# A change to a kernel

A Trainium2 kernel in raw Bass. Each change is traced through the code before it is run; then its result is given, and at the end why.

## The inputs

From the reference program:

~~~python
kernel_name = 'mk_prb_d1_jaxref_r8_58ccf2'
_drawn_inputs = setup_inputs
def setup_inputs(seed: int=0):
    np.random.seed(seed)
    _w = jnp.asarray
    def _L0_attn_setup():
        import jax, jax.numpy as jnp
        import numpy as np
        B, S, D = (2, 256, 256)
        N_HEADS, N_KV_HEADS = (16, 4)
        HEAD_DIM = D // N_HEADS
        def _apply_rope(xh, positions):
            Dh = xh.shape[-1]
            half = Dh // 2
            freqs = 1.0 / 10000.0 ** (jnp.arange(half, dtype=jnp.float32) / half)
            angles = positions[:, None].astype(jnp.float32) * freqs[None, :]
            cos, sin = (jnp.cos(angles), jnp.sin(angles))
            xp = xh.reshape(*xh.shape[:-1], half, 2)
            x0, x1 = (xp[..., 0], xp[..., 1])
            r0 = x0 * cos - x1 * sin
            r1 = x0 * sin + x1 * cos
            return jnp.stack([r0, r1], axis=-1).reshape(xh.shape)
        key = jax.random.key(seed)
        ks = jax.random.split(key, 5)
        x = jax.random.normal(ks[0], (B, S, D), dtype=jnp.float32)
        W_q = jax.random.normal(ks[1], (D, D), dtype=jnp.float32) * 0.02
        W_k = jax.random.normal(ks[2], (D, N_KV_HEADS * HEAD_DIM), dtype=jnp.float32) * 0.02
        W_v = jax.random.normal(ks[3], (D, N_KV_HEADS * HEAD_DIM), dtype=jnp.float32) * 0.02
        W_o = jax.random.normal(ks[4], (D, D), dtype=jnp.float32) * 0.02
        return {'x': x, 'W_q': W_q, 'W_k': W_k, 'W_v': W_v, 'W_o': W_o}
    _L0_attn_in = _L0_attn_setup()
    def _L0_ffn_setup():
        import jax, jax.numpy as jnp
        import numpy as np
        NUM_EXPERTS = 8
        TOP_K = 2
        HIDDEN = 256
        INTER = 256
        SWIGLU_LIMIT = 7.0
        BATCH, SEQ = (4, 256)
        key = jax.random.key(seed)
        k0, k1, k2, k3, k4 = jax.random.split(key, 5)
        x = jax.random.normal(k0, (BATCH, SEQ, HIDDEN), jnp.float32)
        Wr = jax.random.normal(k1, (HIDDEN, NUM_EXPERTS), jnp.float32) * 0.02
        Wg = jax.random.normal(k2, (NUM_EXPERTS, HIDDEN, INTER), jnp.float32) * 0.02
        Wu = jax.random.normal(k3, (NUM_EXPERTS, HIDDEN, INTER), jnp.float32) * 0.02
        Wd = jax.random.normal(k4, (NUM_EXPERTS, INTER, HIDDEN), jnp.float32) * 0.02
        return {'hidden_states': x, 'Wr': Wr, 'Wg': Wg, 'Wu': Wu, 'Wd': Wd}
    _L0_ffn_in = _L0_ffn_setup()
    _d = {'L0_attn_x': _L0_attn_in['x'], 'L0_attn_W_q': _L0_attn_in['W_q'], 'L0_attn_W_k': _L0_attn_in['W_k'], 'L0_attn_W_v': _L0_attn_in['W_v'], 'L0_attn_W_o': _L0_attn_in['W_o'], 'L0_ffn_Wr': _L0_ffn_in['Wr'], 'L0_ffn_Wg': _L0_ffn_in['Wg'], 'L0_ffn_Wu': _L0_ffn_in['Wu'], 'L0_ffn_Wd': _L0_ffn_in['Wd']}
    _x0 = _d['L0_attn_x']
    _d['L0_attn_x'] = jax.random.normal(jax.random.fold_in(jax.random.key(seed), 1), (2, 1024, 256), dtype=_x0.dtype)
    del _x0
    return _d
def setup_inputs(seed=0):
    import zlib
    import numpy as np
    out = dict(_drawn_inputs(seed))
    spreads = {}
    factors = {'L0_attn_W_q': 8.0,
     'L0_attn_W_k': 8.0,
     'L0_attn_W_v': 8.0,
     'L0_attn_W_o': 8.0,
     'L0_ffn_Wr': 5.458,
     'L0_ffn_Wg': 4.736,
     'L0_ffn_Wu': 4.683,
     'L0_ffn_Wd': 4.686}
    for name, (base, spread) in spreads.items():
        noise = np.random.default_rng([zlib.crc32(name.encode()), seed]).standard_normal(out[name].shape)
        drawn = base * np.exp(spread * noise) if base else spread * noise
        out[name] = jnp.asarray(drawn.astype(out[name].dtype))
    for name, factor in factors.items():
        out[name] = (out[name] * factor).astype(out[name].dtype)
    return out
~~~

## The kernel

This version passes the check below. Parts that the changes do not touch are left out, as marked.

~~~python
import math
from contextlib import ExitStack
import numpy as np
import concourse.bass as bass
from concourse import mybir
F32 = mybir.dt.float32
F32R = mybir.dt.float32r
BF16 = mybir.dt.bfloat16
I32 = mybir.dt.int32
U32 = mybir.dt.uint32
ALU = mybir.AluOpType
ACT = mybir.ActivationFunctionType
X_AXIS = mybir.AxisListType.X
P = 128
HD = 16
# ... lines 16 to 18 left out
def build(nc, x, w_q, w_k, w_v, w_o, w_r, w_g, w_u, w_d, cos_t, sin_t, out):
    B, S, D = x.shape
    C = D // P
    NH = w_q.shape[1] // HD
    KV = w_k.shape[1] // HD
    R = NH // KV
    E, _, F = w_g.shape
    NT = B * S // P
    ST_T = S // P
    G = B * KV
    HALF = S // 2
# ... lines 30 to 32 left out
    STACK = 4 * HD
    QUART = HALF // 2
    KCOLS = HALF + QUART
    SLOTS = 2 * NT + E - 1
    STEPS = R // 2 * QT
    TURN = 4
    NI = 4 * STEPS + 1
    NTAKEN = 3 * STEPS + 1
    NV = KV * HD + E
    assert C == 2 and R == 4 and KT == 8 and QT == 4 and E == 8 and HALF == 512 and F == 256
    assert B == 2 and TB * P == HALF
# ... lines 44 to 50 stand in the diff
        def sb(name, shape, dt=F32):
            return ctx.enter_context(nc.sbuf_tensor(name, shape, dt))
        def sem(name):
            return ctx.enter_context(nc.semaphore(name))
        big = sb("big", [P, E * C * 3 * F])
        wgu = big[:, 0:E * C * 2 * F].rearrange("p (e c n) -> p e c n", e=E, c=C)
        wdn = big[:, E * C * 2 * F:].rearrange("p (e c n) -> p e c n", e=E, c=C)
        KC = KV // 2
        attn_t = big[:, 0:KC * B * S].rearrange("p (c t) -> p c t", c=KC)
        probs = [big[:, KC * B * S + i * R * HALF:KC * B * S + (i + 1) * R * HALF]
# ... lines 61 to 63 left out
        xn_t = [sb(f"xn_t{k}", [P, C, HALF]) for k in range(2 * B)]
        wqk = sb("wqk", [P, C, (NH + KV) * HD])
        wvr = sb("wvr", [P, C, KV * HD + E])
        wo_s = sb("wo_s", [P, KV // 2, D])
        cos_s = sb("cos_s", [P, S])
        sin_s = sb("sin_s", [P, S])
        rope_a = [sb(f"rope_a{m}", [P, KCOLS]) for m in range(3)]
        rope_b = [sb(f"rope_b{m}", [P, HALF]) for m in range(3)]
# ... lines 72 to 77 stand in the diff
        rstd = [sb(f"rstd{h}", [P, TB]) for h in range(2)]
        neg_shift = [sb(f"neg_shift{h}", [P, TB]) for h in range(2)]
        eps = sb("eps", [P, 1])
        v_all = sb("v_all", [P, NT, KV * HD])
        ident = sb("ident", [P, P])
# ... lines 83 to 99 left out
        slot_no = sb("slot_no", [P, SLOTS, E])
        slot_ge = sb("slot_ge", [P, SLOTS, E])
        slot_e = sb("slot_e", [P, SLOTS])
        slot_ei = sb("slot_ei", [P, SLOTS], I32)
# ... lines 104 to 111 left out
        token_of = sb("token_of", [P, SLOTS], U32)
        token_part = sb("token_part", [P, SLOTS])
# ... lines 114 to 126 left out
        ka = [sb(f"ka{p}", [P, 2, HALF], F32R) for p in range(2)]
        kb = [sb(f"kb{p}", [P, 2, HALF], F32R) for p in range(2)]
# ... lines 129 to 136 left out
        gain = [xn_t[0][:, i, :] for i in range(2)]
        larger = xn_t[1][:, 0, :]
        in_row = spare.bitcast(BF16)[:, 0:2 * NT * P].rearrange("p (n w) -> p n w", w=P)
        in_tile = rope_low[:, :, :].rearrange("p m q -> p (m q)").bitcast(BF16)[:, 0:2 * NT * 2 * SLOTS].rearrange(
            "p (n s w) -> p n s w", s=2, w=SLOTS)
        hot_tile = spare.bitcast(BF16)[:, 2 * NT * P:2 * NT * (P + SLOTS)].rearrange("p (n w) -> p n w", w=SLOTS)
# ... lines 143 to 149 left out
        pj_ps = [[half_bank(i) for i in ((4, 5, 6) if k % 2 else (0, 1, 3))] for k in range(2 * B)]
        inverse_ps = half_bank(2)[:, 0:2 * SLOTS]
# ... lines 152 to 157 left out
        last_y_ps = gu_ps[SLOTS % 2][:, 0:D]
# ... lines 159 to 162 left out
        def side(o, s):
            return o.rearrange("p (n d) -> p n d", d=32)[:, :, HD * s:HD * (s + 1)]
# ... lines 165 to 170 left out
        stacks_padded = sem("stacks_padded")
# ... lines 172 to 180 left out
        pj_ready = sem("pj_ready")
        pj_copied = sem("pj_copied")
# ... lines 183 to 188 left out
        qk_stored = [sem(f"qk_stored{m}") for m in range(3)]
# ... lines 190 to 216 left out
        ka_loaded = [sem(f"ka_loaded{p}") for p in range(2)]
        kb_loaded = [sem(f"kb_loaded{p}") for p in range(2)]
        v_staged = sem("v_staged")
        mx_scored = sem("mx_scored")
        mx_taken = sem("mx_taken")
# ... lines 222 to 232 left out
        y_gathered = sem("y_gathered")
        mix = sem("mix")
        wo_ready = sem("wo_ready")
        fin_ready = sem("fin_ready")
        stored = [sem(f"stored{i}") for i in range(4)]
# ... lines 238 to 258 stand in the diff
                return []
            return list(range(4 * STEPS * n // SHARED, 4 * STEPS * (n + 1) // SHARED))
        def out_tiles(n):
            return (range(0, KT), range(KT, KT + QT), range(KT + QT, NT))[n]
        def first_use(k):
            return 4 * k + (k > 0)
        def scored(v, i):
            return NI * v + i + (1 if isinstance(v, int) and v == 0 and i < TURN else 0)
        def taken(v, n):
            return NTAKEN * v + n - 1 + (1 if isinstance(v, int) and v == 0 and n < TURN else 0)
# ... lines 269 to 276 left out
        def _(sp):
            for k in range(2 * B):
                sp.dma_start(xs[:, k * TB:(k + 1) * TB, :], xt[:, k * TB:(k + 1) * TB, :]).then_inc(x_loaded[k], 16)
            wo_rows = w_o.rearrange("(r c s d) n -> r s d c n", r=R, s=2, d=HD)
            with sp.Fori(0, E) as e:
                for c in range(C):
                    sp.dma_start(wgu[:, e, c, 0:F], w_g[e, c * P:(c + 1) * P, :]).then_inc(experts_loaded, 16)
                    sp.dma_start(wgu[:, e, c, F:2 * F], w_u[e, c * P:(c + 1) * P, :]).then_inc(experts_loaded, 16)
                    sp.dma_start(wdn[:, e, c, :], w_d[e, c * P:(c + 1) * P, :]).then_inc(experts_loaded, 16)
            for r in range(R):
                for s in range(2):
                    sp.dma_start(wo_s[32 * r + HD * s:32 * r + HD * (s + 1), :, :], wo_rows[r, s]).then_inc(wo_loaded, 16)
            def store_part(q):
                k, m = PARTS[q]
                n, done = q % 3, qk_stored[q % 3]
                b, cols = k // 2, slice(k % 2 * HALF, (k % 2 + 1) * HALF)
                sp.wait_ge(lo_ready, q + 1)
                if m < 2:
                    q_rows = q_hl[b, 8 * m:8 * m + 8, :, cols].rearrange("n (s d) q -> s n d q", s=2)
# ... lines 296 to 313 stand in the diff
                for s in heads:
                    for j in range(2):
# ... lines 316 to 353 stand in the diff
                if not last:
                    sp.wait_ge(mx_scored, NI * (2 * g + 2) - 1)
                    load_ka(g + 2, p)
                for h in range(2):
                    u = 2 * g + h
                    sp.wait_ge(mx_taken, taken(u + 2, TURN))
                    load_m(1 - h)
                    if not last:
                        sp.wait_ge(st_ready, 2 * KT * (u + 1))
                        load_q(g + 2, h, 2 * p + h)
            with sp.Fori(0, G // 2 - 1) as j:
# ... lines 365 to 367 left out
            sp.wait_ge(mx_taken, taken(2 * G, 1))
            load_m(1)
            for t in range(NT):
                sp.wait_ge(fin_ready, t + 1)
                sp.dma_start(out_t[:, t, :], fin[t % 4]).then_inc(stored[t % 4], 16)
            for i in range(4):
                sp.wait_ge(stored[i], 16 * NT // 4)
        @block.gpsimd
        def _(pool):
# ... lines 377 to 389 left out
            pool.iota(slot_no[:, :, :], pattern=[[1, SLOTS], [0, E]], base=0, channel_multiplier=0,
# ... lines 391 to 397 left out
            for p in range(2):
                pool.memset(v_st[p][:, :, HD + 1:], 0.0).then_inc(pool_made, 1)
                pool.memset(v_st[p][:, :, HD:HD + 1], 1.0).then_inc(pool_made, 1)
            pool.wait_ge(pool_made, 16)
            for m in ms:
                pool.memset(m[:, :, :].bitcast(F32), 0.0).then_inc(stacks_padded, 1)
            pool.memset(ones_r[:, :].bitcast(F32), 1.0).then_inc(stacks_padded, 1)
            for m in mx:
                pool.memset(m[:, 0:STEPS, 1:2], -FAR).then_inc(stacks_padded, 1)
# ... lines 407 to 411 left out
            def times_cos(q):
                (k, m), n, rows_q = PARTS[q], q % 3, part_rows(q)
                if not vector_cos(q):
                    pool.wait_ge(pj_copied, 3 * k + m + 1)
# ... lines 416 to 420 left out
            def times_sin(q):
                (k, m), n, rows_q = PARTS[q], q % 3, part_rows(q)
# ... lines 423 to 429 left out
            pool.tensor_tensor(in_tile[:, :, 0, :], hot_tile, tile_first[:, :].unsqueeze(2).to_broadcast([P, 2 * NT, SLOTS]),
                               ALU.mult).then_inc(in_tile_ready, 1)
            times_cos(2)
            pool.wait_ge(xn_stored, 16 * 2 * B)
            pool.wait_ge(tokens_ready, 1)
            for t in range(4):
                gather_rows(t)
                if t < AHEAD:
                    times_sin(t)
# ... lines 439 to 446 stand in the diff
            def stage_v(g, p):
                pool.tensor_copy(v_st[p][:, :, 0:HD],
                                 v_all[:, (g // KV) * ST_T:(g // KV + 1) * ST_T, (g % KV) * HD:(g % KV + 1) * HD]).then_inc(v_staged, 1)
            pool.wait_ge(vr_taken, 4 * B)
# ... lines 451 to 453 left out
            for i in range(4):
                pool.wait_ge(y_stored[i], 16 * len(range(i, SLOTS, 4)))
# ... lines 456 to 471 left out
            for u in range(2 * G - 1):
# ... lines 473 to 476 left out
                pool.tensor_tensor(side(o_n[h], g % 2), side(o_q, 0),
                                   rden[:, :].unsqueeze(2).to_broadcast([P, HALF // 32, HD]), ALU.mult).then_inc(divided, 1)
# ... lines 479 to 481 left out
                if g % 2 and g < G - 1:
                    pool.wait_ge(attn_ready, g + h)
                    q0 = g // KV * S + h * HALF
                    pool.tensor_copy(attn_t[:, g % KV // 2, q0:q0 + HALF], o_t[h]).then_inc(o_t_free, 1)
# ... lines 486 to 489 left out
        def _(act):
            def by_chunk(w):
                return w.rearrange("(c p) n -> p c n", p=P)
            act.dma_start(wvr[:, :, 0:KV * HD], by_chunk(w_v)).then_inc(small_loaded, 16)
            act.dma_start(wvr[:, :, KV * HD:], by_chunk(w_r)).then_inc(small_loaded, 16)
            act.dma_start(wqk[:, :, 0:NH * HD], by_chunk(w_q)).then_inc(small_loaded, 16)
            act.dma_start(wqk[:, :, NH * HD:], by_chunk(w_k)).then_inc(small_loaded, 16)
            act.dma_start(cos_s[:, :], cos_t).then_inc(small_loaded, 16)
            act.dma_start(sin_s[:, :], sin_t).then_inc(small_loaded, 16)
            def copy_columns(k):
                for c in range(C):
                    act.wait_ge(tr_ready, C * k + c + 1)
                    act.activation(xn_t[k][:, c, :], tr_ps[c], ACT.Copy).then_inc(xn_t_ready, 1)
# ... lines 503 to 506 left out
            for k in range(2 * B):
# ... lines 508 to 511 left out
                    last = act.activation(xn[:, k * TB + j, :], xs[:, k * TB + j, :], ACT.Identity,
                                          bias=neg_shift[k % 2][:, j:j + 1], scale=rstd[k % 2][:, j:j + 1])
                last.then_inc(xn_ready, 1)
                if k:
                    copy_columns(k - 1)
# ... lines 517 to 527 stand in the diff
                n, rows_q = q % 3, part_rows(q)
                act.wait_ge(rope_done, q + 1)
                if q >= 3:
                    act.wait_ge(qk_stored[n], stored_before(q))
                act.activation(rope_hi[n][0:rows_q, 0:part_cols(q)], rope_a[n][0:rows_q, 0:part_cols(q)],
                               ACT.Copy).then_inc(hi_ready, 1)
# ... lines 534 to 541 left out
            def expert(t, i, first=False, last=False, beside=()):
                first_gains(beside[0:1])
                act.wait_ge(gu_ready, t + 1)
                act.activation(act_g[i], gu_ps[i][:, 0:F], ACT.Silu).then_inc(silu_ready, 1)
                if not last:
                    act.wait_ge(xt_ready, t + 2)
                    act.activation(rows_t[1 - i].rearrange("p c n -> p (c n)"), xt_ps[1 - i],
                                   ACT.Copy).then_inc(rows_t_ready, 1)
                if not first:
                    act.wait_ge(ht_ready, t)
                    act.activation(act_t[1 - i].rearrange("p c n -> p (c n)"), ht_ps[1 - i],
                                   ACT.Copy).then_inc(act_t_ready, 1)
                first_gains(beside[1:])
            act.wait_ge(xt_ready, 1)
            act.activation(rows_t[0].rearrange("p c n -> p (c n)"), xt_ps[0],
# ... lines 557 to 568 stand in the diff
            def exps(u, first=False, ahead=True):
                for kt in range(KT):
                    s = KT * u + kt
                    if not first or kt >= 2:
                        act.wait_ge(products_done, s - 1)
                    for j in range(2):
                        act.wait_ge(st_ready, 2 * s + j + 1)
                        act.activation(probs[kt % 2][:, 2 * j:2 * j + 2, :].rearrange("p r q -> p (r q)"),
                                       st_ps[j][:, :], ACT.Exp, scale=1.0 / math.sqrt(HD)).then_inc(exp_done, 1)
# ... lines 578 to 585 left out
        def _(dve):
            dve.sem_inc(o_free, 1)
            for b in range(B):
# ... lines 589 to 612 left out
            for b in range(B):
                for h in range(2):
# ... lines 615 to 617 left out
                    vr = vr_ps[k][:, 0:TB * (KV * HD + E)].rearrange("p (t n) -> p t n", t=TB)
                    nc.vector.tensor_copy(v_all[:, t0:t0 + TB, :], vr[:, :, 0:KV * HD]).then_inc(vr_taken, 1)
                    nc.vector.tensor_copy(logits[:, t0:t0 + TB, :], vr[:, :, KV * HD:]).then_inc(vr_taken, 1)
# ... lines 621 to 626 left out
            dve.wait_ge(vr_taken, 4 * B)
            numbers = expert_no[:, 0:NT, :]
            def pick(lg, k):
                link(nc.vector.tensor_reduce(top[:, k, :], lg[:, :, :], X_AXIS, ALU.max))
                link(nc.vector.tensor_tensor(cand[:, :, :], lg[:, :, :],
                                             top[:, k, :].unsqueeze(2).to_broadcast([P, NT, E]), ALU.is_ge))
# ... lines 633 to 635 left out
                link(nc.vector.tensor_tensor(onehot[:, k, :, :], cand[:, :, :],
                                             choice[:, k, :].unsqueeze(2).to_broadcast([P, NT, E]), ALU.is_equal))
# ... lines 638 to 646 left out
            src, step = 0, 1
            while step < 2 * NT:
                a, z = sums[src], sums[1 - src]
                nc.vector.tensor_copy(z[:, 0:step, :], a[:, 0:step, :])
                link(nc.vector.tensor_tensor(z[:, step:, :], a[:, step:, :], a[:, 0:2 * NT - step, :], ALU.add))
                src, step = 1 - src, 2 * step
            incl = sums[src]
            link(nc.vector.tensor_tensor(over[:, :, :], incl[:, 2 * NT - 1, :].unsqueeze(2).to_broadcast([P, E, NT]),
# ... lines 655 to 668 left out
            link(nc.vector.tensor_tensor(totals[:, :, :], totals[:, :, :],
                                         n_tiles[:, :].unsqueeze(1).to_broadcast([P, 2 * NT, E]), ALU.add))
# ... lines 671 to 678 left out
            dve.wait_ge(xn_stored, 16 * 2 * B)
            dve.wait_ge(tr_ready, C * 2 * B)
            nc.vector.tensor_tensor(hot_tile, place_tile[:, :].unsqueeze(2).to_broadcast([P, 2 * NT, SLOTS]),
                                    slot_no[:, :, 0].unsqueeze(1).to_broadcast([P, 2 * NT, SLOTS]),
                                    ALU.is_equal).then_inc(hot_tile_ready, 1)
            for i in range(4):
                n = slice(8 * i, 8 * (i + 1))
                nc.vector.tensor_tensor(in_row[:, n, :],
                                        place_row[:, n].unsqueeze(2).to_broadcast([P, 8, P]),
                                        row_no[:, :].unsqueeze(1).to_broadcast([P, 8, P]), ALU.is_equal).then_inc(in_row_ready, 1)
            def rope_sum(q):
                if 1 <= q <= NP:
                    n, rows_q = (q - 1) % 3, part_rows(q - 1)
                    dve.wait_ge(cos_done, q)
                    dve.wait_ge(sin_done, q)
                    added = nc.vector.tensor_tensor(rope_a[n][0:rows_q, 0:HALF], rope_a[n][0:rows_q, 0:HALF],
                                                    rope_b[n][0:rows_q, :], ALU.add)
                    if PARTS[q - 1][1] < 2:
                        added.then_inc(rope_done, 1)
                    else:
                        added.then_inc(k_summed, 1)
                        dve.wait_ge(k_summed, sum(PARTS[o][1] == 2 for o in range(q)))
                        nc.vector.tensor_tensor(rope_a[n][0:rows_q, HALF:KCOLS], rope_a[n][0:rows_q, 0:QUART],
                                                rope_a[n][0:rows_q, QUART:HALF], ALU.subtract).then_inc(rope_done, 1)
            def rope_step(q):
                if 2 <= q <= NP + 1:
                    n, rows_q = (q - 2) % 3, part_rows(q - 2)
                    dve.wait_ge(hi_ready, q - 1)
                    dve.wait_ge(rope_done, q - 1)
                    if q >= 5:
                        dve.wait_ge(qk_stored[n], stored_before(q - 2))
                    cols_q = part_cols(q - 2)
                    nc.vector.tensor_tensor(rope_lo[n][0:rows_q, 0:cols_q], rope_a[n][0:rows_q, 0:cols_q],
# ... lines 712 to 721 stand in the diff
                                             [d ^ 1 for d in range(32)]).then_inc(swapped, 1)
                    if vector_cos(q):
                        dve.wait_ge(hi_ready, q - 2)
                        dve.wait_ge(lo_ready, q - 2)
                        nc.vector.tensor_tensor(rope_a[n][0:rows_q, 0:HALF], projected(k, m)[0:rows_q, :],
                                                cos_s[0:rows_q, k % 2 * HALF:(k % 2 + 1) * HALF], ALU.mult).then_inc(cos_done, 1)
            rope_step(0)
            link(nc.vector.tensor_tensor(slot_ge[:, :, :], ends[:, :].unsqueeze(1).to_broadcast([P, SLOTS, E]),
# ... lines 730 to 733 left out
            link(nc.vector.tensor_copy(token_part[:, :], inverse_ps[:, 0:SLOTS]))
            nc.vector.tensor_tensor(token_of[:, :], inverse_ps[:, SLOTS:], token_part[:, :], ALU.add).then_inc(tokens_ready, 1)
# ... lines 736 to 739 left out
            for q in range(1, AHEAD):
                rope_sum(q)
                rope_step(q)
            def take_a(v, h, k):
                i = first_use(k) + 1
                dve.wait_ge(mx_scored, scored(v, i))
                nc.vector.reduce_max(mx[h][:, STEPS + k, 0:1], mx_ps[i % 3], axis=X_AXIS).then_inc(mx_taken, 1)
            def take_b(v, h, k):
                i = first_use(k) + 2
                dve.wait_ge(mx_scored, scored(v, i))
                nc.vector.reduce_max(mx[h][:, STEPS + k, 1:2], mx_ps[i % 3], axis=X_AXIS).then_inc(mx_taken, 1)
                dve.wait_ge(mx_scored, scored(v, i + 1))
                dve.wait_ge(gain_ready, STEPS * v + k + 1)
                nc.vector.tensor_tensor_reduce(larger, mx_ps[(i + 1) % 3], gain[k % 2], scale=1.0, scalar=-FAR,
                                               op0=ALU.add, op1=ALU.max,
                                               accum_out=mx[h][:, k, 0:1]).then_inc(mx_taken, 1)
            def join_maxima(v, h):
                dve.wait_ge(mx_taken, taken(v, NTAKEN))
                nc.vector.tensor_reduce(neg_mx[:, :], mx[h][:, :, :], X_AXIS, ALU.max, negate=True).then_inc(neg_mx_ready, 1)
            def split_maxima(v, h, i, sent):
                dve.wait_ge(mx_scored, i)
                if sent is not None:
                    dve.wait_ge(m_loaded[h], sent)
                turned = mx_ps[TURN % 3][0:R * QT, 0:P]
                nc.vector.tensor_copy(m_hi[h][:, :], turned).then_inc(m_hi_ready, 1)
                dve.wait_ge(m_hi_ready, v + 1)
                nc.vector.tensor_tensor(m_lo[h][:, :], turned, m_hi[h][:, :].bitcast(F32), ALU.subtract).then_inc(mx_taken, 1)
            def first_max(n):
# ... lines 768 to 770 left out
                else:
                    take_b(v, v, k)
                    if v and k == 0:
                        split_maxima(0, 0, scored(1, TURN), None)
                    if k == STEPS - 1:
                        join_maxima(v, v)
            def expert(t, i):
                dve.wait_ge(silu_ready, t + 1)
                nc.vector.tensor_scalar(act_g[i], act_g[i], CLAMP, -CLAMP, ALU.min, ALU.max).then_inc(clip_done, 1)
                dve.wait_ge(clip_done, t + 1)
                nc.vector.tensor_tensor(act_h[i], gu_ps[i][:, F:2 * F], act_g[i], ALU.mult).then_inc(act_ready, 1)
            def take_y(t, q, i, stores, y=None):
                dve.wait_ge(y_ready, t + 1)
# ... lines 784 to 803 stand in the diff
                dve.wait_ge(products_done, KT * (u + 1))
                if not first:
                    dve.wait_ge(divided, u)
                nc.vector.transpose(o_q, o_ps).then_inc(o_free, 1)
            def invert_sums(u):
                dve.wait_ge(o_free, u + 2)
                nc.vector.reciprocal(rden[:, :], o_q.rearrange("p (n d) -> p n d", d=32)[:, :, HD]).then_inc(rden_ready, 1)
# ... lines 811 to 814 left out
            def group(g, p, first=False):
                for h in range(2):
                    u = 2 * g + h
                    begun = first and h == 0
                    for k in range(STEPS):
# ... lines 820 to 827 left out
                        if k == 0:
                            split_maxima(u + 1, 1 - h, scored(u + 2, TURN), None if begun else 64 * (g + h))
                    turn_output(u, first and h == 0)
            for g in range(G - 1):
                group(g, g % 2, first=g == 0)
# ... lines 833 to 847 left out
            nc.vector.transpose(attn_t[:, KC - 1, (B - 1) * S:(B - 1) * S + HALF], o_n[0]).then_inc(attn_ready, 1)
# ... lines 849 to 852 left out
            nc.vector.tensor_tensor(side(o_n[1], 1), side(o_q, 0),
                                    rden[:, :].unsqueeze(2).to_broadcast([P, HALF // 32, HD]), ALU.mult).then_inc(divided, 1)
            dve.wait_ge(divided, u + 2)
            nc.vector.transpose(attn_t[:, KC - 1, (B - 1) * S + HALF:B * S], o_n[1]).then_inc(attn_ready, 1)
            finish(2)
        @block.tensor
        def _(pe):
# ... lines 860 to 872 left out
            for k in range(2 * B):
                if k < 2 * B - 1:
                    columns(k + 1)
                pe.wait_ge(xn_t_ready, C * (k + 1))
                for j in range(TB):
                    for c in range(C):
                        last = mm(vr_ps[k][:, j * NV:(j + 1) * NV], xn_t[k][:, c, j * P:(j + 1) * P], wvr[:, c, :],
                                  start=(c == 0), stop=(c == C - 1))
                last.then_inc(vr_ready, 1)
            def queries_keys(k, parts=(0, 1, 2)):
                for m in parts:
                    rows_m = (P, P, KV * HD)[m]
                    if k >= 2:
                        pe.wait_ge(pj_copied, 3 * (k - 2) + m + 1)
                    for c in range(C):
                        last = mm(pj_ps[k][m][0:rows_m, :], wqk[:, c, m * P:m * P + rows_m], xn_t[k][:, c, :],
                                  start=(c == 0), stop=(c == C - 1))
                    last.then_inc(pj_ready, 1)
            pe.wait_ge(vr_taken, 4 * B)
# ... lines 892 to 896 left out
            for k in range(1, 2 * B - 1):
                queries_keys(k)
            queries_keys(2 * B - 1, [0])
# ... lines 900 to 906 left out
            queries_keys(2 * B - 1, [1, 2])
            def score_first(v, q, p, k, ready=None):
                i, j, rows = first_use(k), k // QT, slice(k % QT * P, (k % QT + 1) * P)
                if ready is not None:
                    pe.wait_ge(mx_taken, ready)
                low, high = mx_ps[i % 3], mx_ps[(i + 1) % 3]
                mm(low.rearrange("p (c n) -> p c n", c=2), qs[q][0:STACK, j, rows], ka[p][0:STACK, :, QUART:HALF],
                   start=True, stop=True).then_inc(mx_scored, 1)
                mm(high.rearrange("p (c n) -> p c n", c=2), qs[q][STACK:P, j, rows], ka[p][STACK:P, :, 0:QUART],
                   start=True, stop=True).then_inc(mx_scored, 1)
            def score_second(v, q, p, k, ready):
                i, j, rows = first_use(k) + 2, k // QT, slice(k % QT * P, (k % QT + 1) * P)
                if ready is not None:
                    pe.wait_ge(mx_taken, ready)
                pe.wait_ge(gain_ready, STEPS * v + k + 1)
                high, low = mx_ps[i % 3], mx_ps[(i + 1) % 3]
                mm(high.rearrange("p (c n) -> p c n", c=2), qs[q][STACK:P, j, rows], ka[p][STACK:P, :, QUART:HALF],
                   start=True, stop=True).then_inc(mx_scored, 1)
                mm(low.rearrange("p (c n) -> p c n", c=2), qs[q][0:STACK, j, rows], ka[p][0:STACK, :, 0:QUART],
                   start=True, stop=True).then_inc(mx_scored, 1)
            def before_first(v, k):
                if k == 0:
                    return taken(v, 0)
                return taken(v, took_b0(0) if k == 1 else took_b1(k - 1))
            def before_second(v, k):
                if k == 0:
                    return taken(v, 0)
                return taken(v, TURN if k == 1 else took_b0(k - 1))
            def turn_maxima(v, ready):
                pe.wait_ge(neg_mx_ready, v + 1)
                pe.wait_ge(mx_taken, ready)
                nc.tensor.transpose(mx_ps[TURN % 3][0:R * QT, 0:P], neg_mx[:, :], ident[:, :]).then_inc(mx_scored, 1)
            def first_max(n):
# ... lines 940 to 944 left out
                else:
                    score_second(v, v, 0, k, before_second(v, k) if v or k else None)
                    if v and k == 0:
                        turn_maxima(0, taken(1, took_a(0)))
            expert_reg = [pe.alloc_register(f"expert{i}") for i in range(4)]
# ... lines 950 to 970 left out
            def down(t, i, reused, y=None):
# ... lines 972 to 975 left out
                for c in range(C):
                    last = mm(y_ps[i % 2] if y is None else y, act_t[i % 2][:, c, :], wdn[:, e, c, :], start=(c == 0), stop=(c == C - 1))
                last.then_inc(y_ready, 1)
            def expert(t, i, loads, first=False, last=False, beside=()):
                def products(n):
                    for x in n:
                        first_max(x)
                products(beside[0:1])
                gate_up(t, i)
                if not last:
                    load_expert(t + 1, (i + 1) % 4)
                if not first:
                    act_columns(t - 1, i - 1, not isinstance(t, int) or t >= 2)
                if not last:
                    pe.wait_ge(rows_loaded[(i + 1) % 4], loads)
                    to_columns(t + 1, (i + 1) % 4)
                products(beside[1:])
                if not isinstance(t, int) or t >= 2:
                    down(t - 2, (i - 2) % 4, not isinstance(t, int) or t >= 3)
            pe.wait_ge(experts_known, 1)
            load_expert(0, 0)
# ... lines 997 to 1009 stand in the diff
            def scores(q, v, p, kt, s, j):
                if s is not None:
                    pe.wait_ge(exp_done, 2 * (s - 1) + j + 1)
                out = [st_ps[j][:, i * HALF:(i + 1) * HALF] for i in range(2)]
                half = [slice(STACK * i, STACK * (i + 1)) for i in range(2)]
                keys = slice(kt % QT * P, (kt % QT + 1) * P)
                for i in range(2):
                    mm(out[i], ones_r[half[i], :], ms[v][half[i], j, :], start=True, stop=False)
                for i in range(2):
                    last = mm(out[i], kb[p][half[i], kt // QT, keys], qs[q][half[i], j, :], start=False, stop=True)
                last.then_inc(st_ready, 1)
            def values(p, kt, s, u):
                pe.wait_ge(exp_done, 2 * (s + 1))
                if kt == 0:
                    pe.wait_ge(o_free, u + 1)
                for r in range(R):
# ... lines 1026 to 1032 stand in the diff
            scores(0, 0, 0, 0, None, 1)
            def project_tile(t, chunks):
                for c in chunks:
                    if c == 0:
                        if t >= 3:
                            pe.wait_ge(fin_ready, t - 2)
                        if t == 0:
                            pe.wait_ge(wo_loaded, 16 * 2 * R)
                            pe.wait_ge(o_t_free, 2 + 2 * (G - 2) // 2)
                            pe.wait_ge(mx_taken, taken(2 * G, 1))
# ... lines 1043 to 1054 left out
            def group(g, p, last):
                for h in range(2):
                    u = 2 * g + h
                    ahead = 2 * (1 - p) + h
                    for kt in range(KT):
                        s = KT * u + kt
                        if not last:
# ... lines 1062 to 1075 stand in the diff
                                scores(2 * p + h, h, p, kt + 1, s + 1, j)
                            elif h == 0:
                                scores(2 * p + 1, 1, p, 0, s + 1, j)
                            elif not last:
                                scores(2 * (1 - p), 0, 1 - p, 0, s + 1, j)
                        if not last:
                            score_second(u + 2, ahead, 1 - p, kt, before_second(u + 2, kt))
                            if kt == 0:
                                turn_maxima(u + 1, taken(u + 2, took_a(0)))
# ... lines 1085 to 1099 left out
def rope_tables(seq):
    half = HD // 2
    freqs = (np.float32(1.0) / np.power(np.float32(10000.0), np.arange(half, dtype=np.float32) / np.float32(half))).astype(np.float32)
    angles = np.arange(seq, dtype=np.float32)[:, None] * freqs[None, :]
    dims = np.arange(P) % HD
# ... lines 1105 to 1110 left out
def kernel(**inputs):
# ... lines 1112 to 1117 left out
    args = [nc.dram_tensor(n, a.shape, F32, kind="ExternalInput").ap() for n, a in arrays.items()]
    out = nc.dram_tensor("out", arrays["in_L0_attn_x"].shape, F32, kind="ExternalOutput").ap()
# ... lines 1120 to 1122 left out
~~~

## The check

Each version is built for the chip and then run in the instruction-level simulator with its race detector on. The run must end, and the outputs must be finite and agree with the reference within bounds. A version can fail by a data race, a semaphore race, a deadlock, NaN or inf, wrong values, a read of memory that it has not written, or a refusal by the build. The simulator fills memory that was never written with NaN and refuses most reads of bytes that still belong to an earlier tile.

## Change 1, to the kernel above

~~~diff
--- before.py
+++ after.py
@@ -44,7 +44,7 @@
     xt = x.rearrange("b (t p) d -> p (b t) d", p=P)
     out_t = out.rearrange("b (t p) d -> p (b t) d", p=P)
     q_hl = nc.dram_tensor("q_hl", [B, NH, 2 * HD, S], F32, kind="Internal").ap()
-    k_st = nc.dram_tensor("k_st", [B, KV, STACK, 2, KCOLS], F32, kind="Internal").ap()
+    k_hl = nc.dram_tensor("k_hl", [B, KV, 2 * HD, 2, KCOLS], F32, kind="Internal").ap()
     xn_d = nc.dram_tensor("xn_d", [NT * P, D], F32, kind="Internal").ap()
     rows_out = nc.dram_tensor("rows_out", [SLOTS * P, D], F32, kind="Internal").ap()
     with ExitStack() as ctx:
@@ -72,6 +72,7 @@
         rope_hi = [sb(f"rope_hi{m}", [P, KCOLS], F32R) for m in range(3)]
         rope_low = sb("rope_low", [P, 3, KCOLS], F32R)
         rope_lo = [rope_low[:, m, :] for m in range(3)]
+        last_k = sb("last_k", [P, HALF])
         stats = [sb(f"stats{h}", [P, TB, 6]) for h in range(2)]
         mean_var = [sb(f"mean_var{h}", [P, TB, 2]) for h in range(2)]
         std = [sb(f"std{h}", [P, TB]) for h in range(2)]
@@ -238,21 +239,26 @@
         BLOCKS = 2 * B
         PARTS = [(k, 2) for k in range(BLOCKS - 1)] + [(k, m) for k in range(BLOCKS) for m in range(2)] + [(BLOCKS - 1, 2)]
         NP = len(PARTS)
-        VECTOR_COS = (3, 5, 7)
+        VECTOR_COS = (3, 5, 7, 9, 11)
         AHEAD = 2
+        PART_SLOTS = (0, 2, 4, 6, 8, 10, 12, 16, 20, 24, 28, 32)
+        EARLY_PARTS = 7
+        FIRST_LOAD = 15
         def part_rows(q):
             return P if PARTS[q][1] < 2 else KV * HD
         def part_cols(q):
             return HALF if PARTS[q][1] < 2 else KCOLS
         def vector_cos(q):
-            return PARTS[q][0] == BLOCKS - 1 or q in VECTOR_COS
+            return q in VECTOR_COS
         def projected(k, m):
-            if k == BLOCKS - 1:
-                return pj_ps[k][m]
-            return xn_t[k][:, m, :] if m < 2 else rope_hi[k][:, 0:HALF].bitcast(F32)
+            if m < 2:
+                return xn_t[k][:, m, :]
+            return last_k if k == BLOCKS - 1 else rope_hi[k][:, 0:HALF].bitcast(F32)
         def stored_before(q):
-            return sum(32 if PARTS[o][1] < 2 else 64 for o in range(q % 3, q, 3))
-        SHARED = 21
+            return sum(32 for o in range(q % 3, q, 3))
+        def part_at(t):
+            return PART_SLOTS.index(t) if t in PART_SLOTS else None
+        SHARED = 20
         def shared_with(t):
             n = t - (SLOTS - SHARED)
             if n < 0:
@@ -296,18 +302,12 @@
                     sp.dma_start(q_rows[0], rope_hi[n][:, 0:HALF].bitcast(F32)).then_inc(done, 16)
                     sp.dma_start(q_rows[1], rope_lo[n][:, 0:HALF].bitcast(F32)).then_inc(done, 16)
                 else:
-                    for j, half in enumerate((rope_hi, rope_hi, rope_lo, rope_lo)):
-                        sp.dma_start(k_st[b, :, HD * j:HD * (j + 1), k % 2, :],
+                    for j, half in enumerate((rope_hi, rope_lo)):
+                        sp.dma_start(k_hl[b, :, HD * j:HD * (j + 1), k % 2, :],
                                      half[n][0:KV * HD, :].bitcast(F32)).then_inc(done, 16)
             def store_y(t, i):
                 sp.wait_ge(y_copied, t + 1)
                 sp.dma_start(rows_out[bass.ts(t, P), :], y_s[i]).then_inc(y_stored[i], 16)
-            for q in range(NP):
-                store_part(q)
-                if q >= 2:
-                    store_y(q - 2, (q - 2) % 4)
-            for t in range(NP - 2, NP):
-                store_y(t, t % 4)
             def load_q(g, h, i, heads=(0, 1)):
                 b, kv = g // KV, g % KV
                 src = q_hl[b].rearrange("(r k) d q -> k d r q", k=KV)[kv][:, :, h * HALF:(h + 1) * HALF]
@@ -316,38 +316,53 @@
                         rows_from = STACK * s + 2 * HD * j
                         sp.dma_start(qs[i][rows_from:rows_from + 2 * HD, :, :].bitcast(F32),
                                      src[:, s::2, :]).then_inc(q_loaded[i], 16)
+            def twice(g, j, half, cols):
+                src = k_hl[g // KV, g % KV, HD * j:HD * (j + 1), half, cols]
+                return src.unsqueeze(0).to_broadcast([2, HD, cols.stop - cols.start])
             def load_ka(g, p):
-                src = k_st[g // KV, g % KV]
-                sp.dma_start(ka[p][0:STACK, :, :].bitcast(F32), src[:, :, QUART:KCOLS]).then_inc(ka_loaded[p], 16)
-                sp.dma_start(ka[p][STACK:P, :, :].bitcast(F32), src[:, :, 0:HALF]).then_inc(ka_loaded[p], 16)
+                for half in range(2):
+                    for j in range(2):
+                        low, high = 2 * HD * j, STACK + 2 * HD * j
+                        sp.dma_start(ka[p][low:low + 2 * HD, half, :].bitcast(F32),
+                                     twice(g, j, half, slice(QUART, KCOLS))).then_inc(ka_loaded[p], 16)
+                        sp.dma_start(ka[p][high:high + 2 * HD, half, :].bitcast(F32),
+                                     twice(g, j, half, slice(0, HALF))).then_inc(ka_loaded[p], 16)
             def load_kb(g, p):
-                src = k_st[g // KV, g % KV]
-                for s in range(2):
-                    sp.dma_start(kb[p][STACK * s:STACK * (s + 1), :, :].bitcast(F32),
-                                 src[:, :, 0:HALF]).then_inc(kb_loaded[p], 16)
+                for half in range(2):
+                    for j in range(4):
+                        sp.dma_start(kb[p][2 * HD * j:2 * HD * (j + 1), half, :].bitcast(F32),
+                                     twice(g, j % 2, half, slice(0, HALF))).then_inc(kb_loaded[p], 16)
             def load_m(i):
                 for s in range(2):
                     for row, part in ((STACK * s, m_hi), (STACK * s + 1, m_lo)):
                         sp.dma_start(ms[i][row:row + 1, :, :].rearrange("o j (t c) -> o (j t) c", c=P).bitcast(F32),
                                      part[i][STEPS * s:STEPS * (s + 1), :].bitcast(F32)).then_inc(m_loaded[i], 16)
+            for t in range(SLOTS + 2):
+                q = part_at(t)
+                if q is not None:
+                    store_part(q)
+                n = t - FIRST_LOAD
+                if n == 0:
+                    for m in range(3):
+                        sp.wait_ge(qk_stored[m], sum(32 for o in range(m, EARLY_PARTS, 3)))
+                    load_ka(0, 0)
+                elif n == 1:
+                    load_q(0, 0, 0)
+                elif n in (2, 3):
+                    load_q(0, 1, 1, [n - 2])
+                elif n == 4:
+                    load_ka(1, 1)
+                elif n == 5:
+                    load_kb(0, 0)
+                elif n in (6, 7, 8, 9):
+                    load_q(1, (n - 6) // 2, 2 + (n - 6) // 2, [n % 2])
+                if t == SLOTS - 4:
+                    sp.wait_ge(mx_taken, taken(1, TURN))
+                    load_m(0)
+                if t >= 2:
+                    store_y(t - 2, (t - 2) % 4)
             for m in range(3):
                 sp.wait_ge(qk_stored[m], stored_before(NP + m))
-            for t in range(NP, SLOTS):
-                if t == SLOTS - 7:
-                    sp.wait_ge(mx_taken, taken(1, TURN))
-                    load_m(0)
-                n = t - NP
-                if n == 0:
-                    load_ka(0, 0)
-                elif n in (1, 2, 3, 4):
-                    load_q(0, (n - 1) // 2, (n - 1) // 2, [(n - 1) % 2])
-                elif n == 5:
-                    load_ka(1, 1)
-                elif n == 6:
-                    load_kb(0, 0)
-                elif n in (7, 8, 9, 10):
-                    load_q(1, (n - 7) // 2, 2 + (n - 7) // 2, [(n - 7) % 2])
-                store_y(t, t % 4)
             def period(g, p, last):
                 sp.wait_ge(st_ready, 2 * KT * 2 * g + 1)
                 load_kb(g + 1, 1 - p)
@@ -439,8 +454,8 @@
             for t in range(4, SLOTS):
                 pool.wait_ge(xt_ready, t - 3)
                 gather_rows(t)
-                q = t - 4 + AHEAD
-                if q < NP:
+                if part_at(t - 4) is not None and part_at(t - 4) + AHEAD < NP:
+                    q = part_at(t - 4) + AHEAD
                     if q >= 3:
                         times_cos(q)
                     times_sin(q)
@@ -517,11 +532,13 @@
             copy_columns(2 * B - 1)
             act.wait_ge(diff_ready, 1)
             act.activation(gate_t[:, 1, :], gate_t[:, 0, :], ACT.Exp).then_inc(gate_exp, 1)
-            for k in range(BLOCKS - 1):
+            def copy_projected(k):
                 act.wait_ge(pj_ready, 3 * (k + 1))
                 for m in range(3):
                     rows_m = (P, P, KV * HD)[m]
                     act.activation(projected(k, m)[0:rows_m, :], pj_ps[k][m][0:rows_m, :], ACT.Copy).then_inc(pj_copied, 1)
+            for k in range(BLOCKS - 1):
+                copy_projected(k)
             act.wait_ge(hot_tile_ready, 1)
             act.activation(in_tile[:, :, 1, :], hot_tile, ACT.Copy, scale=partition_no[:, 0:1]).then_inc(in_tile_ready, 1)
             def high_part(q):
@@ -557,12 +574,11 @@
                            ACT.Copy).then_inc(rows_t_ready, 1)
             for q in range(AHEAD - 1):
                 high_part(q)
-            for t in range(NP):
-                expert(t, t % 2, first=t == 0)
-                if t + AHEAD - 1 < NP:
-                    high_part(t + AHEAD - 1)
-            for t in range(NP, SLOTS):
-                expert(t, t % 2, last=t == SLOTS - 1, beside=shared_with(t))
+            copy_projected(BLOCKS - 1)
+            for t in range(SLOTS):
+                expert(t, t % 2, first=t == 0, last=t == SLOTS - 1, beside=shared_with(t))
+                if part_at(t) is not None and part_at(t) + AHEAD - 1 < NP:
+                    high_part(part_at(t) + AHEAD - 1)
             act.wait_ge(ht_ready, SLOTS)
             act.activation(act_t[(SLOTS - 1) % 2].rearrange("p c n -> p (c n)"), ht_ps[(SLOTS - 1) % 2],
                            ACT.Copy).then_inc(act_t_ready, 1)
@@ -712,10 +728,7 @@
                                             rope_hi[n][0:rows_q, 0:cols_q].bitcast(F32), ALU.subtract).then_inc(lo_ready, 1)
                 if q < NP:
                     (k, m), n, rows_q = PARTS[q], q % 3, part_rows(q)
-                    if k < BLOCKS - 1:
-                        dve.wait_ge(pj_copied, 3 * k + m + 1)
-                    else:
-                        dve.wait_ge(pj_ready, 3 * k + m + 1)
+                    dve.wait_ge(pj_copied, 3 * k + m + 1)
                     if q >= 3:
                         dve.wait_ge(rope_done, q - 2)
                     nc.vector.stream_shuffle(rope_b[n][0:rows_q, :], projected(k, m)[0:rows_q, :],
@@ -784,20 +797,18 @@
                 if stores is not None:
                     dve.wait_ge(y_stored[q], stores)
                 nc.vector.tensor_copy(y_s[q], y_ps[i] if y is None else y).then_inc(y_copied, 1)
-            for t in range(NP):
-                expert(t, t % 2)
-                if t >= 2:
-                    take_y(t - 2, (t - 2) % 4, t % 2, 16 * ((t - 2) // 4) if t >= 6 else None)
-                rope_sum(t + AHEAD)
-                rope_step(t + AHEAD)
-            for t in range(NP, SLOTS):
+            for t in range(SLOTS):
                 todo = shared_with(t)
                 for n in todo[0:1]:
                     first_max(n)
                 expert(t, t % 2)
                 for n in todo[1:]:
                     first_max(n)
-                take_y(t - 2, (t - 2) % 4, t % 2, 16 * ((t - 2) // 4))
+                if t >= 2:
+                    take_y(t - 2, (t - 2) % 4, t % 2, 16 * ((t - 2) // 4) if t >= 6 else None)
+                if part_at(t) is not None:
+                    rope_sum(part_at(t) + AHEAD)
+                    rope_step(part_at(t) + AHEAD)
             for t in range(SLOTS - 2, SLOTS):
                 take_y(t, t % 4, t % 2, 16 * (t // 4), last_y_ps if t == SLOTS - 1 else None)
             def turn_output(u, first=False):
@@ -997,13 +1008,12 @@
             pe.wait_ge(experts_loaded, 16 * 3 * C * E)
             pe.wait_ge(rows_loaded[0], 16)
             to_columns(0, 0)
-            for t in range(NP):
-                expert(t, t % 4, 16 * ((t + 1) // 4 + 1), first=t == 0)
-            pe.wait_ge(stacks_padded, 5)
-            for t in range(NP, SLOTS):
+            for t in range(SLOTS):
                 if t == SLOTS - SHARED:
-                    pe.wait_ge(ka_loaded[0], 32)
-                expert(t, t % 4, 16 * ((t + 1) // 4 + 1), last=t == SLOTS - 1, beside=shared_with(t))
+                    pe.wait_ge(stacks_padded, 5)
+                    pe.wait_ge(pj_copied, 3 * BLOCKS)
+                    pe.wait_ge(ka_loaded[0], 128)
+                expert(t, t % 4, 16 * ((t + 1) // 4 + 1), first=t == 0, last=t == SLOTS - 1, beside=shared_with(t))
             act_columns(SLOTS - 1, (SLOTS - 1) % 4)
             down(SLOTS - 2, (SLOTS - 2) % 4, True)
             down(SLOTS - 1, (SLOTS - 1) % 4, False, last_y_ps)
@@ -1026,7 +1036,7 @@
                     last = mm(o_ps[32 * r:32 * (r + 1), :], v_st[p][:, kt, :], probs[kt % 2][:, r, :],
                               start=(kt == 0), stop=(kt == KT - 1))
                 last.then_inc(products_done, 1)
-            pe.wait_ge(kb_loaded[0], 32)
+            pe.wait_ge(kb_loaded[0], 128)
             pe.wait_ge(m_loaded[0], 64)
             scores(0, 0, 0, 0, None, 0)
             pe.wait_ge(y_copied, SLOTS)
@@ -1062,14 +1072,14 @@
                             if kt == 0:
                                 pe.wait_ge(q_loaded[ahead], 64 * ((g - p) // 2 + p) + 64)
                                 if h == 0:
-                                    pe.wait_ge(ka_loaded[1 - p], 32 * ((g - p) // 2 + p) + 32)
+                                    pe.wait_ge(ka_loaded[1 - p], 128 * ((g - p) // 2 + p) + 128)
                             score_first(u + 2, ahead, 1 - p, kt, before_first(u + 2, kt))
                         if last and h == 0 and kt == 0:
                             turn_maxima(u + 1, taken(u + 2, 0))
                         if kt == KT - 1 and h == 0:
                             pe.wait_ge(m_loaded[1], 64 * (g + 1))
                         if kt == KT - 1 and h == 1 and not last:
-                            pe.wait_ge(kb_loaded[1 - p], 32 * ((g - p) // 2 + p) + 32)
+                            pe.wait_ge(kb_loaded[1 - p], 128 * ((g - p) // 2 + p) + 128)
                             pe.wait_ge(m_loaded[0], 64 * (g + 2))
                         for j in range(2):
                             if kt < KT - 1:
~~~

### Trace

1. The hunks in order.
 - `k_st` [.., 64, 2, 768] becomes `k_hl` [.., 32, 2, 768] in DRAM.
 - New `last_k` in SBUF, 2 KiB per partition.
 - `VECTOR_COS` gains 9 and 11. New part slots, `projected`, `stored_before` at 32 per part, `SHARED` 20.
 - K stores: two DMAs, not four.
 - SP: broadcasting `load_ka` and `load_kb`, and one loop over all slots with loads from slot 15.
 - Pool: parts follow `part_at(t - 4)`.
 - ScalarE: `copy_projected(3)` before the experts, and one expert loop.
 - VectorE: `pj_copied` waits and one expert loop.
 - PE: waits move to slot 19; ka/kb counts become 128.

2. Constants. NT=16, SLOTS=39, BLOCKS=4, NP=12, STEPS=8. Parts 0,1,2 are K of blocks 0,1,2. Parts 3,4 are Q of block 0, 5,6 of block 1, 7,8 of block 2, 9,10 of block 3, and part 11 is K of block 3. `PART_SLOTS` has 12 entries, so part 6 is at slot 12, 7 at 16, 9 at 24, 11 at 32.

3. Does the new K layout put the same rows in `ka` and `kb`? The old stack was hi, hi, lo, lo in blocks of 16. `twice(g, 0, ..)` repeats the 16 hi rows into 32 partitions, and j=1 repeats lo into the next 32. The upper half starts at 64 with columns 0:512, the lower takes 256:768. `kb` uses `j % 2` over four groups of 32, giving hi, hi, lo, lo twice. Both match the old rows. The source has a zero step, which the Trainium skill allows on the source side of a DMA ("a source may repeat"). [2,16,512] against [32,512] has equal element order.

4. Counts. `load_ka` makes 2*2*2=8 DMAs, 128; `load_kb` 2*4=8, also 128. PE waits `128 * ((g - p) // 2 + p) + 128`: g=0 asks 128 on index 1, g=1 asks 256 on index 0, its second load. The counts close.

5. Is DRAM written before it is read? At t=15 SP waits on sums over `range(m, 7, 3)`: m=0 parts 0,3,6 gives 96, m=1 parts 1,4 gives 64, m=2 parts 2,5 gives 64. Those parts were issued by slot 12, and part 7 is not issued until slot 16, so no later DMA can fill the sums. Groups 0 and 1 are in batch 0 and read K parts 0,1 and Q parts 3 to 6. All are covered. Batch 1 is read after the final wait, 4*32=128 per semaphore.

6. Reuse of `rope_hi` and `rope_lo`. ScalarE and VectorE wait `stored_before(q)`: for q=3 it is 32, for q=11 it is parts 2,5,8, 96. Each part makes two DMAs. K parts no longer give 64, in agreement.

7. Does `copy_projected(3)` overwrite `xn_t[3]` while PE reads it? It waits `pj_ready` 12, which follows `queries_keys(3, [1, 2])`. PE matmuls complete in program order, so the `vr` products and all projections have read the tile. `last_k` gets rows 0:64 before part 11 reads rows 0:64 behind `pj_copied` 12. Part 10 moves to Pool, which now reads `xn_t[3][:, 1, :]` in SBUF, not PSUM; the printed wait gives `pj_copied` 11. Legal and ordered.

8. Can that copy stall ScalarE before the experts? It stands after `high_part(0)` and `xt_ready` 1. PE first raises `xt_ready` in `to_columns(0, 0)`, which comes after all queries. `queries_keys(3)` waits for at most `pj_copied` 6, already issued in the loop over blocks 0 to 2. No cycle.

9. PSUM. `pj_ps[3]` lies in banks 4,5,6, and VectorE used to read it during slots up to about 10. ScalarE now empties it before expert 0. The shared maxima start at slot 19 after `pe.wait_ge(pj_copied, 12)`, so a reuse of those banks by `mx_ps` is ordered.

10. Aliases `gain` = `xn_t[0]` and `larger` = `xn_t[1][:, 0, :]`. Parts 3 to 5 read these before. Slot 12 handles the sum of part 7, and ScalarE's `high_part(7)` after slot 12 waits `rope_done` 8. Every sum waits `cos_done` and `sin_done`, so all readers of parts 3 to 5 are finished before slot 19. Closed.

11. The rope chain with gaps. Slot 0: VectorE sums part 1, writes lo of part 0 and shuffles part 2; ScalarE makes hi of part 1. Slot 16 (part 7): sum of 8, lo of 7, shuffle and cosine of 9. hi of 7 was made at slot 12 and the sine of 8 in Pool's trip t=12+4=16, released by `xt_ready` 13. Slot 32 (part 11): only lo of 11, whose hi came at slot 28. Pool covers q=2 at t=4 up to q=11 at t=28. Nothing is skipped.

12. Can `cos_done` be met by the wrong increment? Pool's part 10 comes at trip 24 after `xt_ready` 21; VectorE issued part 9 at slot 16. The expert chain puts part 9 well before it. Part 11 is issued on VectorE after its wait for 11. Pool's lines 416 to 420 are left out; nothing printed breaks the count.

13. Deadlock with SP. In slot t SP stores the part made by VectorE in slot t, then y of t-2, also made there. VectorE at t needs y store t-6, done by SP slot t-4. PE at 19 needs loads issued at 15 and 16. SP at 35 waits `taken(1, TURN)` = 28. That comes with product 17; 32*11//20=17, so it falls in slot 30. `load_q(0,1,1)` is at 17 and 18, while v=1 begins at slot 29. No cycle.

14. Shared slots with 20: slot 28 takes 14 and 15, slot 29 takes 16, slot 30 takes 17 and 18. The join at 15 precedes the turn at 17. Gains on ScalarE come before its `high_part` in each slot, so VectorE's maxima do not wait on that slot's part. The padding wait of 5 counts 2+1+2 and precedes every score, and `load_m(0)` follows through `mx_taken`.

15. `y_stored` sequence: y(28) in slot 30 waits 16*7=112 on index 0; stores 0 to 24 give exactly that. The loop to 41 stores y 37 and 38. Closed.

16. Space grows by 2 KiB per partition; the total cannot be formed from the printed lines.

17. Weighing: the riskiest new access is the overwrite of `xn_t[3]` by the projections, closed by `act.wait_ge(pj_ready, 3 * (k + 1))`. What stays open is small: unseen Pool waits and hidden aliases. The forecast is that the version runs correctly.

Verdict before the run: it passes the check (chance of passing: 80 in 100).

### Result

The version passed the check. It also gave the right result on a Trainium2 chip.

## Why change 1 passed

A near version failed with a semaphore race:

~~~text
SemaphoreRace: PE (I-7761) waits for semaphore $167 ka_loaded0 >= 192, which can be met by SP (I-359) (incremented it to 144), SP (I-362) (incremented it to 160), SP (I-367) (incremented it to 176), SP (I-372) (incremented it to 192) and also by SP (I-377) (incremented it to 208), SP (I-382) (incremented it to 224), SP (I-387) (incremented it to 240), SP (I-392) (incremented it to 256): on hardware the wait may pass after either.
~~~

From that version to this one:

~~~diff
--- before.py
+++ after.py
@@ -1073,5 +1073,5 @@
                                 pe.wait_ge(q_loaded[ahead], 64 * ((g - p) // 2 + p) + 64)
                                 if h == 0:
-                                    pe.wait_ge(ka_loaded[1 - p], 64 * ((g - p) // 2 + p) + 128)
+                                    pe.wait_ge(ka_loaded[1 - p], 128 * ((g - p) // 2 + p) + 128)
                             score_first(u + 2, ahead, 1 - p, kt, before_first(u + 2, kt))
                         if last and h == 0 and kt == 0:
@@ -1080,5 +1080,5 @@
                             pe.wait_ge(m_loaded[1], 64 * (g + 1))
                         if kt == KT - 1 and h == 1 and not last:
-                            pe.wait_ge(kb_loaded[1 - p], 64 * ((g - p) // 2 + p) + 128)
+                            pe.wait_ge(kb_loaded[1 - p], 128 * ((g - p) // 2 + p) + 128)
                             pe.wait_ge(m_loaded[0], 64 * (g + 2))
                         for j in range(2):
~~~

The easiest break is the completion count. Each `load_ka` now issues 2·2·2 = 8 DMAs and each `load_kb` 2·4 = 8, so one load adds 128 to its semaphore.

The wait `pe.wait_ge(ka_loaded[1 - p], 128 * ((g - p) // 2 + p) + 128)` asks for whole loads. For index 0 it asks 256 at g=1, reached only when all eight DMAs of the second load are complete.

The near version had `64 * ((g - p) // 2 + p) + 128`. At g=0 that gives 128 on index 1, which is right. At g=1 it gives 192 on index 0. The first load brings the count to 128 and the second raises it from 144 to 256, so any four of its eight DMAs satisfy 192. The message names exactly that: `ka_loaded0 >= 192`, with SP increments to 144 through 192 and also 208 through 256. PE could then read `ka[0]` rows that have not landed. The `kb_loaded` wait had the same formula and is likely the same fault; no message names it.

The deciding rule comes from the message, and the Trainium skill's DMA page agrees: DMAs from one queue need not complete in issue order, so only the full count shows that all data has landed.

The trace in hindsight. The forecast was right, and step 4 decided it: eight DMAs per load, 128 each, and waits of 128 and 256. Step 5 does the same for the stores, with sums 96, 64 and 64 over parts 0 to 6 and part 7 not issued before slot 16.

Among the steps resting partly on left-out lines are 12 (Pool's cosine body), 14 (the gain order on ScalarE and the number of padded tiles) and 9 (the exact banks of `mx_ps`). Step 16 could form no space total. The pass settles that the build has room for `last_k`, and that the simulator found no race or deadlock there; the correct chip run covers the result.

To carry over. When a load is split into more DMAs, recompute both the base and the per-round step of every wait on its semaphore, and check the second round, where a step that is too small lets only part of a load pass.
